# A change to a kernel

A Trainium2 kernel in Tile. Each change is traced through the code before it is run; then its result is given, and at the end why.

## The inputs

The reference program's inputs, by name, type and shape:

~~~text
x: float32 [2, 128, 64, 64]
L0_conv_gn_w: float32 [128]
L0_conv_gn_b: float32 [128]
L0_conv_w_qkv: float32 [384, 128]
L0_conv_b_qkv: float32 [384]
L0_conv_w_proj: float32 [128, 128]
L0_conv_b_proj: float32 [128]
L1_ffn_sigma: float32 [16]
L1_ffn_phi: float32 [4096, 16]
L1_ffn_M_u: float32 [4, 3, 128, 128]
L1_ffn_M_phi_plus: float32 [4, 16, 128, 128]
L1_ffn_M_phi_minus: float32 [4, 16, 128, 128]
L1_ffn_log_weights: float32 [4]
L1_ffn_gumbel: float32 [4]
~~~

## The kernel

This version passes the check below. Parts that the changes do not touch are left out, as marked.

~~~python
from contextlib import ExitStack
import numpy as np
import concourse.bacc as bacc
import concourse.bass as bass
import concourse.tile as tile
from concourse import mybir
from concourse._compat import with_exitstack
from concourse.bass_utils import run_bass_kernel_spmd
from concourse.masks import make_identity
F32 = mybir.dt.float32
F16 = mybir.dt.float16
BF16 = mybir.dt.bfloat16
AF = mybir.ActivationFunctionType
ALU = mybir.AluOpType
AX = mybir.AxisListType
P = 128
B, C, HH, WW = 2, 128, 64, 64
L = HH * WW
NH = 4
CH = C // NH
NT = L // P
NQ = L // 512
HALF = L // 2
GT = 3
BESIDE, DONE = (1, 5, 9), (2, 4, 6, 8)
NJ = HALF // P
NG = 32
NK = 16
NU = 3
NBR = 4
NI = 32
BP = NI // 2
NF = P
NW = NF // 4
NDI = 2 * BP - 1
TROW = NDI * NK
DROWS = 2 * BP + 1
WC = 4
NCH = NW // WC
QK_SCALE = 256.0
SCORE_SCALE = QK_SCALE**-2
MAX_SCORE = 9.5
NV = 3
SHIFT2 = 64.0
@with_exitstack
def conv_attn_hybrid(ctx: ExitStack, tc: tile.TileContext, io):
    nc = tc.nc
    const = ctx.enter_context(tc.tile_pool(name="const", bufs=1))
    dram = ctx.enter_context(tc.tile_pool(name="dram", bufs=1, space=bass.MemoryType.DRAM))
    ident = const.tile([P, P], F32, name="ident")
    make_identity(nc, ident)
    gmat = const.tile([P, P], F32, name="gmat")
    nc.sync.dma_start(gmat, io["gmat"])
    gnw = const.tile([P, 2], F32, name="gnw")
    nc.sync.dma_start(gnw, io["gn"])
    bp = const.tile([P, C], F32, name="bp")
    nc.gpsimd.dma_start(bp, io["bp"].partition_broadcast(P))
    neg_half = const.tile([P, NT], F32, name="neg_half")
    nc.gpsimd.memset(neg_half, -0.5)
    nshift = const.tile([P, 1], F32, name="nshift")
    nc.gpsimd.memset(nshift, -SHIFT2)
    bound = const.tile([1, B, NH], F32, name="bound")
    def rstd_of(out, var, scale, eps, n):
        nc.vector.tensor_scalar(out, var, scale, eps, ALU.mult, ALU.add)
        nc.gpsimd.tensor_tensor(out, out, neg_half[:, :n], ALU.pow)
    def pool(stack, name, bufs=1, **kw):
        return stack.enter_context(tc.tile_pool(name=name, bufs=bufs, reuse_waits="tile", **kw))
    def banks(stack):
        psum = pool(stack, "psum", 2, space=bass.MemoryType.PSUM)
        return psum, lambda name: psum.tile([P, 512], F32, tag="ms", name=name)
    def chain(*parts):
        for p in parts:
            yield from p
    def group_norm(b, bank, p1, px):
        xi = px.tile([P, L], F32, tag="a", name=f"xi{b}")
        xn = px.tile([P, L], F32, tag="b", name=f"xn{b}")
        st = p1.tile([P, NQ, 6], F32, tag="gst", name=f"gst{b}")
        yield xn
        for i in range(NQ):
            cols = bass.ts(i, 512)
            (nc.sync if i % 2 else nc.gpsimd).dma_start(xi[:, cols], io["x"][b][:, cols])
        for i in range(NQ):
            nc.vector.bn_stats(st[:, i, :], xi[:, bass.ts(i, 512)])
        mv = p1.tile([P, 2], F32, tag="gmv", name=f"gmv{b}")
        nc.vector.bn_aggr(mv, st)
        yield
        yield
        pm = bank(f"gn_mean{b}")
        nc.tensor.matmul(pm[:, 0:1], gmat, mv[:, 0:1], start=True, stop=True)
        g = p1.tile([P, 6], F32, tag="gg", name=f"gg{b}")
        mean, dev, var, rstd, sc, bi = (g[:, i : i + 1] for i in range(6))
        nc.vector.tensor_copy(mean, pm[:, 0:1])
        nc.vector.tensor_tensor(dev, mv[:, 0:1], mean, ALU.subtract)
        nc.vector.tensor_tensor(dev, dev, dev, ALU.mult)
        nc.vector.tensor_tensor(var, dev, mv[:, 1:2], ALU.add)
        yield
        pv = bank(f"gn_var{b}")
        nc.tensor.matmul(pv[:, 0:1], gmat, var, start=True, stop=True)
        n = float(NG * L)
        rstd_of(rstd, pv[:, 0:1], n / (n - 1.0), 1e-6, 1)
        nc.vector.tensor_tensor(sc, rstd, gnw[:, 0:1], ALU.mult)
        nc.vector.tensor_tensor(bi, mean, sc, ALU.mult)
        nc.vector.tensor_tensor(bi, gnw[:, 1:2], bi, ALU.subtract)
        xb = xi.rearrange("p (j i) -> p i j", i=NI)
        for i in range(NQ):
            nc.vector.tensor_scalar(
                xn[:, bass.ts(i, 512)].rearrange("p (i j) -> p i j", j=P),
                xb[:, 4 * i : 4 * i + 4, :],
                sc,
                bi,
                ALU.mult,
                ALU.add,
            )
        yield
    def to_tokens(b, tok, xn, bank):
        for i in range(NQ):
            pt = bank(f"xT{b}_{i}").rearrange("p (t c) -> p t c", c=C)
            for t in range(4):
                nc.tensor.transpose(pt[:, t, :], xn[:, bass.ts(4 * i + t, P)], ident)
            nc.vector.tensor_tensor(
                tok[b][:, 4 * i : 4 * i + 4, :],
                pt,
                bp.unsqueeze(1).to_broadcast([P, 4, C]),
                ALU.add,
            )
            yield
    def layer0(tok, px, beside_last):
        with ExitStack() as l0:
            p1 = pool(l0, "l0_1")
            p2 = pool(l0, "l0_2", 2)
            psum = pool(l0, "l0_psum", 2, space=bass.MemoryType.PSUM)
            def bank(name):
                return psum.tile([P, 512], F32, tag="ms", name=name, bufs=1)
            running = False
            def product(*args, **kw):
                i = nc.tensor.matmul(*args, **kw)
                if running:
                    tc.keep_in_program_order(i)
            wqk = p1.tile([P, 2, P], F32, name="wqk")
            nc.scalar.dma_start(wqk, io["wqk"])
            bqk = p1.tile([P, 2, 2], F32, name="bqk")
            nc.scalar.dma_start(bqk, io["bqk"])
            wv = p1.tile([P, C], F32, name="wv")
            nc.scalar.dma_start(wv, io["wv"])
            bv = p1.tile([P, C], F32, name="bv")
            nc.gpsimd.dma_start(bv, io["bv"].partition_broadcast(P))
            wp = p1.tile([P, C], F32, name="wp")
            nc.scalar.dma_start(wp, io["wpT"])
            heads = p1.tile([P, 2], F32, name="heads")
            nc.scalar.dma_start(heads, io["heads"])
            def prepare(b, pr, xn):
                u = f"{b}_{pr}"
                qs = p2.tile([P, 2, L], F16, tag="qs", name=f"qs{u}")
                ks = p2.tile([P, 2, L], F16, tag="ks", name=f"ks{u}")
                v = p2.tile([P, NT, 2, NV * CH + 1], BF16, tag="v", name=f"v{u}")
                size = p2.tile([P, NQ], F32, tag="size", name=f"size{u}")
                def rotate(i, hi, lo):
                    cols = bass.ts(i, 512)
                    tab = p2.tile([P, 2, 512], F32, tag="tab", name=f"tab{u}_{i}")
                    nc.gpsimd.dma_start(tab, io["rot"][pr][:, :, cols])
                    pa = bank(f"pa{u}_{i}")
                    product(pa, wqk[:, pr, :], xn[:, cols], start=True, stop=True)
                    t1 = p2.tile([P, 512], F32, tag="t1", name=f"t1{u}_{i}", bufs=1)
                    nc.vector.stream_shuffle(t1, pa, [c ^ 1 for c in range(32)])
                    t0 = p2.tile([P, 512], F32, tag="t0", name=f"t0{u}_{i}", bufs=1)
                    for part, t in enumerate((pa, t1)):
                        nc.vector.scalar_tensor_tensor(
                            (t0, t1)[part], t, bqk[:, pr, part : part + 1], tab[:, part, :], ALU.add, ALU.mult
                        )
                    nc.vector.tensor_tensor(t0, t0, t1, ALU.add)
                    nc.vector.tensor_reduce(
                        size[:, i : i + 1], t0, AX.X, ALU.max, apply_absolute_value=True
                    )
                    (nc.scalar.copy if (b, pr) == (0, 0) else nc.vector.tensor_copy)(hi, t0)
                    nc.vector.tensor_tensor(lo, t0, hi, ALU.subtract)
                    yield
                def values(i):
                    pv = bank(f"pv{u}_{i}")[:, : 2 * 2 * CH].rearrange("p (t g c) -> p t g c", g=2, c=CH)
                    for t in range(2):
                        product(
                            pv[:, t, :, :],
                            xn[:, bass.ts(2 * i + t, P)],
                            wv[:, 2 * CH * pr : 2 * CH * pr + 2 * CH],
                            start=True,
                            stop=True,
                        )
                    bvb = bv[:, 2 * CH * pr : 2 * CH * pr + 2 * CH].rearrange("p (g c) -> p g c", g=2)
                    left = p2.tile([P, 2, 2, CH], F32, tag="left", name=f"left{u}_{i}", bufs=1)
                    nc.vector.tensor_tensor(left, pv, bvb.unsqueeze(1).to_broadcast([P, 2, 2, CH]), ALU.add)
                    for n in range(NV):
                        dst = v[:, 2 * i : 2 * i + 2, :, CH * n : CH * n + CH]
                        nc.vector.tensor_copy(dst, left)
                        if n + 1 < NV:
                            nc.vector.tensor_tensor(left, left, dst, ALU.subtract)
                    yield
                def steps():
                    nc.gpsimd.memset(v[:, :, :, NV * CH :], 1.0)
                    for i2 in range(NQ // 2):
                        term = [
                            p2.tile([P, 1024], F16, tag=f"term{n}", name=f"term{n}{u}_{i2}") for n in range(2)
                        ]
                        for h in range(2):
                            yield from rotate(2 * i2 + h, *(x[:, bass.ts(h, 512)] for x in term))
                        for s, stack in enumerate((qs, ks)):
                            for g in range(2):
                                for r in range(4):
                                    src = term[r // 2 if s else r % 2]
                                    at = 64 * s + CH * g
                                    nc.sync.dma_start(
                                        stack[CH * r : CH * r + CH, g, bass.ts(i2, 1024)],
                                        src[at : at + CH, :],
                                    )
                        for h in range(4):
                            yield from values(4 * i2 + h)
                    top = p2.tile([P, 1], F32, tag="top", name=f"top{u}")
                    nc.vector.reduce_max(top, size, axis=AX.X)
                    keys = p2.tile([64, 1], F32, tag="keys", name=f"keys{u}")
                    nc.sync.dma_start(keys, top[64:, :])
                    yield
                    nc.vector.tensor_tensor(keys, keys, top[:64, :], ALU.mult)
                    yield
                    pk = bank(f"bound{u}")
                    nc.tensor.matmul(pk[0:1, 0:2], keys, heads[:64, :], start=True, stop=True)
                    nc.vector.tensor_copy(bound[:, b, 2 * pr : 2 * pr + 2], pk[0:1, 0:2])
                    yield
                return qs, ks, v, steps()
            ao = [None, None]
            def divide(b, h, c, accs):
                u = f"{b}_{h}_{c}"
                if h == 0 and c == 0:
                    ao[b] = p1.tile([P, L], F32, tag="ao", name=f"ao{b}")
                rows = slice(CH * h, CH * h + CH)
                own = ao[b][rows, bass.ts(c, 1024)]
                terms = [accs[CH * n : CH * n + CH, :] for n in range(NV)]
                rec = p2.tile([CH, 1024 // CH], F32, tag="rec", name=f"rec{u}")
                nc.sync.dma_start(rec, accs[NV * CH :, :].rearrange("o (r s) -> o r s", r=CH))
                nc.vector.tensor_tensor(own, terms[0], terms[1], ALU.add)
                yield
                nc.vector.tensor_tensor(own, own, terms[2], ALU.add)
                nc.vector.reciprocal(rec, rec)
                back = dram.tile([CH, 1024 // CH], F32, tag="rec", name=f"back{u}", bufs=4)
                nc.sync.dma_start(back, rec)
                yield
                times = accs[:CH, :]
                nc.sync.dma_start(times, back.rearrange("r s -> (r s)").partition_broadcast(CH))
                yield
                nc.vector.tensor_tensor(own, own, times, ALU.mult)
                yield
            def project(b, c):
                for i in range(4 * c, 4 * c + 4):
                    po = bank(f"po{b}_{i}")[:, : 2 * C].rearrange("p (t c) -> p t c", c=C)
                    for t in range(2):
                        product(po[:, t, :], ao[b][:, bass.ts(2 * i + t, P)], wp, start=True, stop=True)
                    dst = tok[b][:, 2 * i : 2 * i + 2, :]
                    nc.vector.tensor_tensor(dst, po, dst, ALU.add)
                    yield
            done = iter(())
            units = [(b, pr) for b in range(B) for pr in range(2)]
            norm = group_norm(0, bank, p1, px)
            xn = next(norm)
            for _ in norm:
                pass
            qs, ks, v, steps = prepare(0, 0, xn)
            for _ in steps:
                pass
            beside = to_tokens(0, tok, xn, bank)
            pending = []
            accs = None
            def weigh(acc, g, tiles, v, e):
                for n, t in enumerate(tiles):
                    product(
                        acc[: NV * CH + 1, :], v[:, t, g, :], e[:, n, :], start=(t == 0), stop=(t == NT - 1)
                    )
            def close(b, h, i, acc):
                nonlocal done, accs
                c, half = divmod(i, 2)
                if half == 0:
                    accs = p2.tile([NV * CH + 1, 1024], F32, tag="accs", name=f"accs{b}_{h}_{c}", bufs=1)
                nc.vector.tensor_copy(accs[:, bass.ts(half, 512)], acc[: NV * CH + 1, :])
                if half:
                    done = chain(done, divide(b, h, c, accs), project(b, c) if h == NH - 1 else ())
            def late():
                work, end = pending.pop(0)
                weigh(*work)
                if end is not None:
                    close(*end)
            running = True
            groups = [range(t, min(t + GT, NT)) for t in range(0, NT, GT)]
            for n, (b, pr) in enumerate(units):
                if n + 1 < len(units):
                    nxt = units[n + 1]
                    if nxt[1] == 0:
                        norm = group_norm(nxt[0], bank, p1, px)
                        xn = next(norm)
                        after = prepare(*nxt, xn)
                        beside = chain(beside, norm, after[3])
                    else:
                        after = prepare(*nxt, xn)
                        beside = chain(beside, after[3])
                else:
                    beside = beside_last(bank)
                for g in range(2):
                    for i in range(NQ):
                        acc = psum.tile([P, 512], F32, tag="acc", name=f"acc{b}_{pr}_{g}_{i}", bufs=1)
                        for m, tiles in enumerate(groups):
                            ps = psum.tile([P, GT, 512], F32, tag="st", name=f"s{b}_{pr}_{g}_{i}_{m}")
                            for k, t in enumerate(tiles):
                                product(
                                    ps[:, k, :],
                                    ks[:, g, bass.ts(t, P)],
                                    qs[:, g, bass.ts(i, 512)],
                                    start=True,
                                    stop=True,
                                )
                            e = p2.tile([P, GT, 512], F16, tag="e", name=f"e{b}_{pr}_{g}_{i}_{m}", bufs=3)
                            own = slice(0, len(tiles))
                            nc.scalar.activation(e[:, own, :], ps[:, own, :], AF.Exp, scale=SCORE_SCALE)
                            if len(pending) == 2:
                                late()
                            end = (b, 2 * pr + g, i, acc) if m + 1 == len(groups) else None
                            pending.append(((acc, g, tiles, v, e), end))
                            if m in BESIDE:
                                next(beside, None)
                            elif m in DONE:
                                next(done, None)
                if n + 1 < len(units):
                    for _ in beside:
                        pass
                    qs, ks, v, _ = after
                    beside = to_tokens(nxt[0], tok, xn, bank) if nxt[1] == 0 else iter(())
            while pending:
                late()
            for _ in chain(done, beside):
                pass
    def layer0_any(tok, px, beside_last):
        with ExitStack() as l0:
            psum, bank = banks(l0)
            p1 = pool(l0, "l0_1")
            p2 = pool(l0, "l0_2", 2)
            p3 = pool(l0, "l0_3", 3)
            def pair_bank(name):
                return psum.tile([P, 2, 512], F32, tag="st", name=name)
            def acc_bank(name):
                return psum.tile([P, 2, 512], F32, tag="acc", name=name, bufs=1)[:, 0, :]
            wqk = p1.tile([P, 2, 2, 2, P], F32, name="wqk")
            nc.scalar.dma_start(wqk, io["wqk_any"])
            bqk = p1.tile([P, 2, 2, 2], F32, name="bqk")
            nc.scalar.dma_start(bqk, io["bqk_any"])
            wv = p1.tile([P, C], F32, name="wv")
            nc.scalar.dma_start(wv, io["wv"])
            wp = p1.tile([2 * CH, 2, C], F32, name="wp")
            nc.scalar.dma_start(wp, io["wp"])
            bv = p1.tile([P, C], F32, name="bv")
            nc.gpsimd.dma_start(bv, io["bv"].partition_broadcast(P))
            ones = p1.tile([P, CH], F32, name="ones")
            nc.gpsimd.memset(ones, 1.0)
            def normed(b):
                steps = group_norm(b, bank, p1, px)
                xn = next(steps)
                for _ in steps:
                    pass
                for _ in to_tokens(b, tok, xn, bank):
                    pass
                return xn
            qz = [p1.tile([P, L], F32, name=f"qz{g}") for g in range(2)]
            for q in qz:
                nc.gpsimd.memset(q, 0.0)
            def keys_values(b, pr, xi):
                u = f"{b}_{pr}"
                k = p2.tile([P, L], F32, tag="k", name=f"k{u}")
                v = p2.tile([P, NT, 2, CH + 1], F32, tag="v", name=f"v{u}")
                def steps():
                    for i in range(NQ):
                        cols = bass.ts(i, 512)
                        t1, pa, tab = rotary_parts(b, pr, 1, i, xi)
                        nc.vector.scalar_tensor_tensor(
                            k[:, cols], pa, bqk[:, 1, pr, 0:1], tab[:, 0, :], ALU.add, ALU.mult
                        )
                        nc.gpsimd.tensor_tensor(k[:, cols], k[:, cols], t1, ALU.add)
                        yield
                    nc.gpsimd.memset(v[:, :, :, CH:], 1.0)
                    bvb = bv[:, 64 * pr : 64 * pr + 64].rearrange("p (g c) -> p g c", g=2)
                    for i in range(NT // 8):
                        pv = bank(f"pv{u}_{i}").rearrange("p (t g c) -> p t g c", g=2, c=CH)
                        for t in range(8):
                            nc.tensor.matmul(
                                pv[:, t, :, :],
                                xi[:, bass.ts(8 * i + t, P)],
                                wv[:, 64 * pr : 64 * pr + 64],
                                start=True,
                                stop=True,
                            )
                        nc.vector.tensor_tensor(
                            v[:, 8 * i : 8 * i + 8, :, 0:CH],
                            pv,
                            bvb.unsqueeze(1).to_broadcast([P, 8, 2, CH]),
                            ALU.add,
                        )
                        yield
                return k, v, steps()
            def rotary_parts(b, pr, s, i, xi):
                u = f"{b}_{pr}_{s}_{i}"
                cols = bass.ts(i, 512)
                tab = p2.tile([P, 2, 512], F32, tag="tab", name=f"tab{u}")
# ... lines 405 to 409 left out
                t1 = p2.tile([P, 512], F32, tag="t1", name=f"t1{u}")
# ... lines 411 to 413 left out
                return t1, pa, tab
            def queries(b, pr, i, xi):
                cols = bass.ts(i, 512)
                t1, pa, tab = rotary_parts(b, pr, 0, i, xi)
                for g in range(2):
                    rows = slice(64 * g, 64 * g + CH)
                    dst = qz[g][rows, cols]
                    nc.vector.scalar_tensor_tensor(
                        dst, pa[rows, :], bqk[rows, 0, pr, 0:1], tab[rows, 0, :], ALU.add, ALU.mult
                    )
                    nc.gpsimd.tensor_tensor(dst, dst, t1[rows, :], ALU.add)
                    nc.gpsimd.memset(qz[g][64 * g + CH : 64 * g + CH + 1, cols], 0.0)
            def row_maxima(b, pr, k):
                u = f"{b}_{pr}"
                part = p2.tile([P, 2, NT, NQ], F32, tag="part", name=f"part{u}")
# ... lines 429 to 436 left out
                neg = p2.tile([P, 2, NT], F32, tag="neg", name=f"neg{u}")
# ... lines 438 to 440 left out
                negT = p2.tile([2 * NT, P], F32, tag="negT", name=f"negT{u}")
# ... lines 442 to 448 left out
            def attend(b, pr, k, v, chunk_read, beside):
                u = f"{b}_{pr}"
                def finish(i, accs):
                    back = bank(f"rec{u}_{i}")
                    ao = p2.tile([2 * CH, 512], F32, tag="ao", name=f"ao{u}_{i}")
# ... lines 454 to 463 left out
                def weigh(acc, t, e):
                    for g in range(2):
                        nc.tensor.matmul(
                            acc[64 * g : 64 * g + CH + 1, :],
                            v[:, t, g, :],
                            e[:, g, :],
                            start=(t == 0),
                            stop=(t == NT - 1),
                        )
                done = None
                for i in range(NQ):
                    acc = acc_bank(f"acc{u}_{i}")
                    late = None
                    for t in range(NT):
# ... lines 478 to 482 left out
                        e = p3.tile([P, 2, 512], F32, tag="e", name=f"e{u}_{i}_{t}")
# ... lines 484 to 493 left out
                    accs = p2.tile([P, 512], F32, tag="accs", name=f"accs{u}_{i}")
# ... lines 495 to 521 left out
    tables = dram.tile([NF, 2, 2, 2 * TROW], F32, name="tables")
    rows = [dram.tile([2, DROWS, NF, C], F32, name=f"rows{b}") for b in range(B)]
    base = [dram.tile([C, NI, P], F32, name=f"base{b}") for b in range(B)]
    def layer_stats(p, src, u, eps=1e-5):
        mv = p.tile([P, NT, 2], F32, tag="lmv", name=f"lmv{u}", bufs=1)
        rs = p.tile([P, NT], F32, tag="lrs", name=f"lrs{u}", bufs=1)
        yield mv, rs
        for t in range(NT):
            st = p.tile([P, 6], F32, tag="lst", name=f"lst{u}_{t}", bufs=2)
            nc.vector.bn_stats(st, src[:, t, :])
            nc.vector.bn_aggr(mv[:, t, :], st)
            if t % 4 == 3:
                yield
        rstd_of(rs, mv[:, :, 1], 1.0, eps, NT)
        yield
    def normed(dst, src, stats, t):
        mv, rs = stats
        nc.vector.tensor_scalar(dst, src, mv[:, t, 0:1], rs[:, t : t + 1], ALU.subtract, ALU.mult)
    def weighted_sum(dst, src, w):
        nc.vector.tensor_scalar(dst, src[:, 0], w[:, 0:1], None, ALU.mult)
        for i in range(1, NBR):
            nc.vector.scalar_tensor_tensor(dst, src[:, i], w[:, i : i + 1], dst, ALU.mult, ALU.add)
    def network(layer0):
        with ExitStack() as st:
            layers(st, layer0)
    def layers(st, layer0):
        psum_a, right0, right1, right2 = (st.enter_context(ExitStack()) for _ in range(4))
        tok = [None, pool(right0, "tok1", side="right").tile([P, NI, C], F32, name="tok1")]
        tok[0] = pool(right1, "tok0", side="right").tile([P, NI, C], F32, name="tok0")
        px = pool(right2, "px", side="right")
        def normalise(b, p, ytag, yttag, bank):
            y = p.tile([P, NT, C], F32, tag=ytag, name=f"y{b}")
            yT = p.tile([P, L], F32, tag=yttag, name=f"yT{b}")
            def steps():
                stats = layer_stats(p, tok[b], f"a{b}")
                mv = next(stats)
                yield from stats
                for i in range(NQ):
                    for t in range(4 * i, 4 * i + 4):
                        normed(y[:, t, :], tok[b][:, t, :], mv, t)
                    yield
                    pt = bank(f"yT{b}_{i}")
                    for t in range(4):
                        nc.tensor.transpose(pt[:, bass.ts(t, P)], y[:, 4 * i + t, :], ident)
                    nc.vector.tensor_copy(yT[:, bass.ts(i, 512)], pt)
                    yield
            return y, yT, steps()
        ys = [None, None]
        def beside_last(bank):
            *ys[0], steps = normalise(0, px, "a", "b", bank)
            yield from steps
        layer0(tok, px, beside_last)
        psum, bank = banks(psum_a)
        ffw = pool(st, "ffw")
        mx = ffw.tile([P, NK, 2, C], F32, name="mx")
        gw = ffw.tile([P, 2, P], F32, name="gw")
        fw = ffw.tile([P, 4, NF], F32, name="fw")
        nc.sync.dma_start(fw, io["fw"])
        mu = ffw.tile([P, NU, C], F32, name="mu")
        mask = ffw.tile([P, P], F32, name="mask")
        pi = [pool(st, "ff_in0", 2), None]
        def filters(p):
            phi = p.tile([P, 2, TROW], F32, name="phi")
            nc.sync.dma_start(phi, io["phi"])
            yield
            for s in range(2):
                tb = p.tile([P, 2, 2 * TROW], F32, tag="tb", name=f"tb{s}")
# ... lines 589 to 600 left out
        def branch_weights(p):
            lg = p.tile([P, 2, NBR], F32, name="lg")
            nc.gpsimd.dma_start(lg[:, 0, :], io["log_weights"].partition_broadcast(P))
            nc.gpsimd.dma_start(lg[:, 1, :], io["gumbel"].partition_broadcast(P))
            z = p.tile([P, NBR], F32, name="z")
            nc.vector.tensor_tensor(z, lg[:, 0, :], lg[:, 1, :], ALU.add)
            zm = p.tile([P, 1], F32, name="zm")
            nc.vector.tensor_reduce(zm, z, AX.X, ALU.max, negate=True)
            zs = p.tile([P, 1], F32, name="zs")
            soft = p.tile([P, NBR], F32, name="soft")
# ... lines 611 to 613 left out
            sm = p.tile([P, 1], F32, name="sm")
            nc.vector.reduce_max(sm, soft, axis=AX.X)
            top = p.tile([P, NBR], F32, name="top")
            nc.vector.tensor_scalar(top, soft, sm, None, ALU.is_equal)
            free = p.tile([P, NBR], F32, name="free")
# ... lines 619 to 624 left out
            wbr = p.tile([P, NBR], F32, name="wbr")
            nc.vector.tensor_tensor(wbr, top, soft, ALU.subtract)
            nc.vector.tensor_tensor(wbr, wbr, soft, ALU.add)
            ends = p.tile([P, NBR, P], F32, name="ends")
# ... lines 629 to 631 left out
        def matrices(p):
            wbr = branch_weights(p)
            mu_raw = p.tile([P, NBR, NU, C], F32, tag="raw", name="mu_raw")
# ... lines 635 to 638 left out
            sig = p.tile([P, NK], F32, name="sig")
            nc.gpsimd.dma_start(sig, io["sigma"].partition_broadcast(P))
            quarter = p.tile([P, NK], F32, name="quarter")
            nc.gpsimd.memset(quarter, 0.25)
            nc.gpsimd.tensor_tensor(sig, sig, quarter, ALU.pow)
            coef = p.tile([P, NK, NBR], F32, name="coef")
# ... lines 645 to 647 left out
            for k in range(NK):
                raw = p.tile([P, NBR, 2, C], F32, tag="raw", name=f"raw{k}")
# ... lines 650 to 652 left out
                pm = p.tile([P, 2, C], F32, tag="pm", name=f"pm{k}")
# ... lines 654 to 657 left out
        def attend(b, p, y, yT, beside):
            den = p.tile([P, NT, NQ], F32, tag="den", name=f"den{b}")
            oT = p.tile([P, NQ, 512], F32, tag="oT", name=f"oT{b}")
            def scores(j, i, e, h):
                ps = psum.tile([P, 2, 512], F32, tag="st", name=f"y{b}_{j}_{i}_{h}")
                for q in range(2):
                    t = 4 * j + 2 * h + q
                    nc.tensor.matmul(
                        ps[:, q, :], yT[:, bass.ts(t, P)], yT[:, bass.ts(i, 512)], start=True, stop=True
                    )
                for q in range(2):
                    t = 4 * j + 2 * h + q
                    nc.scalar.activation(
                        e[:, 2 * h + q, :], ps[:, q, :], AF.Exp, bias=nshift, accum_out=den[:, t, i : i + 1]
                    )
            def turn(j, i, e, u):
                pt = bank(f"eT{b}_{j}_{i}_{u}")
                for t in range(4):
                    nc.tensor.transpose(pt[:, bass.ts(t, P)], e[:, t, bass.ts(u, P)], ident)
                eT = p.tile([P, 512], F32, tag="eT", name=f"eT{b}_{j}_{i}_{u}", bufs=5)
                nc.scalar.activation(eT, pt, AF.Copy, accum_out=den[:, 4 * i + u, j : j + 1])
                return eT
            def weigh(acc, first, es, start, stop):
                for t, e in enumerate(es):
                    nc.tensor.matmul(
                        acc, y[:, first + t, :], e, start=(start and t == 0), stop=(stop and t == len(es) - 1)
                    )
            def close(j, acc):
                fin = p.tile([P, 512], F32, tag="fin", name=f"fin{b}_{j}")
                if j:
                    nc.vector.tensor_tensor(fin, acc[:, 0, :], oT[:, j, :], ALU.add)
                else:
                    nc.vector.tensor_copy(fin, acc[:, 0, :])
                rden = p.tile([P, 4], F32, tag="rden", name=f"rden{b}_{j}")
                nc.vector.reduce_sum(rden, den[:, 4 * j : 4 * j + 4, :], axis=AX.X)
                nc.vector.reciprocal(rden, rden)
                pt = bank(f"o{b}_{j}")
                for t in range(4):
                    nc.tensor.transpose(pt[:, bass.ts(t, P)], fin[:, bass.ts(t, P)], ident)
                for t in range(4):
                    dst = tok[b][:, 4 * j + t, :]
                    nc.vector.scalar_tensor_tensor(
                        dst, pt[:, bass.ts(t, P)], rden[:, t : t + 1], dst, ALU.mult, ALU.add
                    )
# ... lines 702 to 717 left out
            for j in range(NQ):
                acc = psum.tile([P, 2, 512], F32, tag="acc", name=f"oacc{b}_{j}", bufs=1)
                for i in range(j, NQ):
                    e = p.tile([P, 4, 512], F32, tag="e", name=f"ey{b}_{j}_{i}", bufs=2)
# ... lines 722 to 736 left out
        def feed(b, p, bank):
# ... lines 738 to 741 left out
            def taps(i, uT):
                oc = p.tile([P, 4, P], F32, tag="oc", name=f"oc{b}_{i}", bufs=1)
# ... lines 744 to 757 left out
            for i in range(NQ):
                un = p.tile([P, 4, C], F32, tag="un", name=f"un{b}_{i}")
# ... lines 760 to 762 left out
                for c in range(2):
                    uh = p.tile([P, 4, C], F32, tag="uh", name=f"uh{b}_{i}_{c}")
# ... lines 765 to 772 left out
                uT = p.tile([P, 6, P], F32, tag="uT0" if i == 0 else "uT", name=f"uT{b}_{i}", bufs=1 if i == 0 else 2)
# ... lines 774 to 785 left out
            ul = p.tile([P, 2, C], F32, tag="ul", name=f"ul{b}", bufs=1)
# ... lines 787 to 818 left out
        def ordered(instruction):
            return tc.keep_in_program_order(instruction)
        def one_bank(name):
            return pc.tile([P, 512], F32, tag="bk", name=name)
        STREAM = {(0, 0): 0, (0, 1): 2, (1, 0): 1, (1, 1): 0}
        FIRST = (0, BP + 1, BP)
        def chunk(b, ro, ch, s):
            u = f"{b}_{ro}_{ch}_{s}"
            tt = pi[s].tile([P, WC, 2 * BP * NK], F32, tag="tt", name=f"tt{u}")
            ut = pi[s].tile([P, WC, C], F32, tag="ut", name=f"ut{u}")
# ... lines 829 to 843 left out
        def convolve(u, tt, ut, x):
            for w in range(WC):
                for g2 in range(2):
                    pu = pc.tile([P, 2, 512], F32, tag="cv", name=f"cv{u}_{w}_{g2}", bufs=3)
# ... lines 848 to 856 left out
        def mix(ch, s, x, acc, oh):
            for k in range(NK):
                ordered(
                    nc.tensor.matmul(
                        acc, mx[:, k, s, :], x[:, k, :], start=(s == 0 and k == 0), stop=(s == 1 and k == NK - 1)
                    )
                )
                if (k + 1) % (NK // WC) == 0 and k + 1 < NK:
                    yield
            if s == 1:
                (nc.scalar.copy if ch % 2 else nc.vector.tensor_copy)(oh[:, bass.ts(ch, 512)], acc)
            yield
        def back(b, ro, oh, outs, p):
# ... lines 870 to 873 left out
            if ro == 0:
                outs[b] = p.tile([P, L], F32, tag="out", name=f"out{b}", bufs=1)
            outr = outs[b].rearrange("p (j q r) -> p r q j", q=BP, r=2)
            for p4 in range(BP // 4):
                u = f"{b}_{ro}_{p4}"
                had = p.tile([P, 4, P], F32, tag="had", name=f"had{u}")
                nc.sync.dma_start(had, baser[:, ro, 4 * p4 : 4 * p4 + 4, :])
                v = p.tile([P, 2, 4, C], F32, tag="v", name=f"v{u}")
# ... lines 882 to 899 left out
        beside = feed(1, late_pool, one_bank)
        for b in range(B):
            for ro in range(2):
                oh = po.tile([P, L], F32, tag="oh", name=f"oh{b}_{ro}")
                for ch in range(NCH):
                    acc = pc.tile([P, 512], F32, tag="acc", name=f"m{b}_{ro}_{ch}")
                    for s in range(2):
                        u = f"{b}_{ro}_{ch}_{s}"
                        tt, ut = chunk(b, ro, ch, s)
                        x = px.tile([P, NK, WC * 4 * 2 * BP], F32, tag="x", name=f"x{u}")
# ... lines 910 to 920 left out
        for _ in chain(late, beside):
            pass
    network(layer0)
    most = const.tile([1, 1], F32, name="most")
    nc.vector.tensor_reduce(most, bound.rearrange("o b h -> o (b h)"), AX.X, ALU.max)
    bad = const.tile([1, 1], F32, name="bad")
    nc.vector.tensor_scalar(bad, most, MAX_SCORE / SCORE_SCALE, None, ALU.is_le)
    nc.vector.tensor_scalar(bad, bad, -1.0, 1.0, ALU.mult, ALU.add)
    flag = const.tile([1, 1], mybir.dt.int32, name="flag")
# ... lines 930 to 933 left out
def _rotary():
# ... lines 935 to 942 left out
    cos = np.repeat(np.cos(freqs), 2, axis=1).T
    scale = 1.0 / np.sqrt(np.sqrt(CH))
    sign = np.where(np.arange(C) % 2 == 0, -1.0, 1.0)[:, None]
    tab = np.zeros((2, P, 2, L), np.float32)
    for h in range(NH):
        pr, g = divmod(h, 2)
        own = slice(CH * h, CH * h + CH)
        tab[pr, 64 * g : 64 * g + CH, 0] = cos[own] * scale
        tab[pr, 64 * g : 64 * g + CH, 1] = (sin * sign)[own] * scale
        tab[pr, 64 * g + CH, 0] = 1.0
    both = np.stack([cos * scale, sin * sign * scale], axis=1) * QK_SCALE
    both = both.reshape(2, 1, 2 * CH, 2, L).repeat(2, axis=1).reshape(2, P, 2, L)
    order = (NI * np.arange(P) + np.arange(NI)[:, None]).ravel()
    return both.astype(np.float32)[..., order], tab[..., order]
def _filters(phi):
    lag = BP * np.arange(P)[:, None] + BP - 1 - np.arange(NDI)
    rows = np.zeros((BP + HALF, 2, NK), np.float32)
    rows[BP:] = phi.reshape(HALF, 2, NK)
    return rows[BP + lag].transpose(0, 2, 1, 3).reshape(P, 2, TROW)
def _transforms():
    w, j = np.arange(NF), np.arange(P)
    def turn(n):
        theta = np.pi * ((2 * w + 1) * n % (4 * NF)) / (2 * NF)
        return [np.cos(theta), -np.sin(theta)]
    fw = np.stack(turn(j[:, None]) + turn(j[:, None] + 1), axis=1)
    gw = np.stack(turn(j[:, None]), axis=1).transpose(2, 1, 0) / NF
    gw = gw.reshape(4, NW, 2, P).swapaxes(0, 1).reshape(NF, 2, P)
    return {"fw": fw.astype(np.float32), "gw": gw.astype(np.float32)}
def _layouts(a):
    w, bias = a["L0_conv_w_qkv"], a["L0_conv_b_qkv"]
    wqk = np.zeros((P, 2, 2, 2, P), np.float32)
    bqk = np.zeros((P, 2, 2, 2), np.float32)
    for s in range(2):
        for h in range(NH):
            pr, g = divmod(h, 2)
            rows = slice(64 * g, 64 * g + CH)
            for sw in range(2):
                ch = C * s + (CH * h + np.arange(CH) ^ sw)
                wqk[:, s, pr, sw, rows] = w[ch].T
                bqk[rows, s, pr, sw] = bias[ch]
            if s == 1:
                bqk[64 * g + CH, s, pr, 0] = 1.0
    pairs = np.arange(C).reshape(2, 1, 2 * CH) + C * np.arange(2)[:, None]
    pairs = pairs.reshape(2, P)
    both = np.stack([pairs, pairs ^ 1], axis=1)
    heads = np.kron(np.eye(2), np.ones((CH, 1)))
    rot, rot_any = _rotary()
    wp = a["L0_conv_w_proj"].T.reshape(2, 2 * CH, C).transpose(1, 0, 2)
    out = {
        "x": a["x"].reshape(B, C, L),
        "gmat": np.kron(np.full((NG, NG), 1.0 / NG), np.eye(C // NG)).astype(np.float32),
        "gn": np.stack([a["L0_conv_gn_w"], a["L0_conv_gn_b"]], axis=1),
        "wqk": w[pairs].transpose(2, 0, 1),
        "bqk": bias[both].transpose(2, 0, 1),
        "wqk_any": wqk,
        "bqk_any": bqk,
        "wv": w[2 * C :].T,
        "bv": bias[2 * C :],
        "wp": wp,
        "wpT": a["L0_conv_w_proj"].T,
        "heads": np.tile(heads, (2, 1)).astype(np.float32),
        "bp": a["L0_conv_b_proj"],
        "rot": rot,
        "rot_any": rot_any,
        "sigma": a["L1_ffn_sigma"],
# ... lines 1008 to 1015 left out
    }
    return {n: np.ascontiguousarray(v) for n, v in out.items()}
def kernel(**inputs):
    arrays = _layouts({n: np.asarray(v) for n, v in inputs.items()})
    nc = bacc.Bacc("TRN2", target_bir_lowering=False, num_devices=1)
    io = {
        n: nc.dram_tensor(f"in_{n}", v.shape, mybir.dt.from_np(v.dtype), kind="ExternalInput").ap()
        for n, v in arrays.items()
    }
    io["out"] = nc.dram_tensor("out", (B, C, L), F32, kind="ExternalOutput").ap()
    with tile.TileContext(nc) as tc:
        conv_attn_hybrid(tc, io)
    r = run_bass_kernel_spmd(nc, [{f"in_{n}": v for n, v in arrays.items()}], core_ids=[0])
    return r.results[0]["out"].reshape(B, C, HH, WW)
~~~

## The check

Each version is built for the chip and then run in the instruction-level simulator with its race detector on. The run must end, and the outputs must be finite and agree with the reference within bounds. A version can fail by a data race, a semaphore race, a deadlock, NaN or inf, wrong values, a read of memory that it has not written, or a refusal by the build. The simulator fills memory that was never written with NaN and refuses most reads of bytes that still belong to an earlier tile. Tile gives a tile its slot at its first write; tiles of one tag take their slots in the order in which the code first writes them, while other ready work may be reordered; a deadlock over slots is found when the kernel is built.

## Change 1, to the kernel above

~~~diff
--- before.py
+++ after.py
@@ -78,9 +78,13 @@
         yield xn
         for i in range(NQ):
             cols = bass.ts(i, 512)
-            (nc.sync if i % 2 else nc.gpsimd).dma_start(xi[:, cols], io["x"][b][:, cols])
+            load = (nc.sync if i % 2 else nc.gpsimd).dma_start(xi[:, cols], io["x"][b][:, cols])
+            if b:
+                tc.keep_in_program_order(load)
         for i in range(NQ):
-            nc.vector.bn_stats(st[:, i, :], xi[:, bass.ts(i, 512)])
+            stats = nc.vector.bn_stats(st[:, i, :], xi[:, bass.ts(i, 512)])
+            if b:
+                tc.keep_in_program_order(stats)
         mv = p1.tile([P, 2], F32, tag="gmv", name=f"gmv{b}")
         nc.vector.bn_aggr(mv, st)
         yield
@@ -103,14 +107,12 @@
         nc.vector.tensor_tensor(bi, gnw[:, 1:2], bi, ALU.subtract)
         xb = xi.rearrange("p (j i) -> p i j", i=NI)
         for i in range(NQ):
-            nc.vector.tensor_scalar(
-                xn[:, bass.ts(i, 512)].rearrange("p (i j) -> p i j", j=P),
-                xb[:, 4 * i : 4 * i + 4, :],
-                sc,
-                bi,
-                ALU.mult,
-                ALU.add,
-            )
+            dst = xn[:, bass.ts(i, 512)].rearrange("p (i j) -> p i j", j=P)
+            src = xb[:, 4 * i : 4 * i + 4, :]
+            if b == 0 and i >= NQ // 2:
+                nc.scalar.activation(dst, src, AF.Identity, bias=bi, scale=sc)
+            else:
+                nc.vector.tensor_scalar(dst, src, sc, bi, ALU.mult, ALU.add)
         yield
     def to_tokens(b, tok, xn, bank):
         for i in range(NQ):
@@ -131,13 +133,12 @@
             psum = pool(l0, "l0_psum", 2, space=bass.MemoryType.PSUM)
             def bank(name):
                 return psum.tile([P, 512], F32, tag="ms", name=name, bufs=1)
-            running = False
             def product(*args, **kw):
-                i = nc.tensor.matmul(*args, **kw)
-                if running:
-                    tc.keep_in_program_order(i)
+                tc.keep_in_program_order(nc.tensor.matmul(*args, **kw))
             wqk = p1.tile([P, 2, P], F32, name="wqk")
-            nc.scalar.dma_start(wqk, io["wqk"])
+            nc.scalar.dma_start(wqk, io["wqk"][:, :2])
+            partner = p2.tile([P, P], F32, tag="accs", name="partner", bufs=1)
+            nc.scalar.dma_start(partner, io["wqk"][:, 2])
             bqk = p1.tile([P, 2, 2], F32, name="bqk")
             nc.scalar.dma_start(bqk, io["bqk"])
             wv = p1.tile([P, C], F32, name="wv")
@@ -154,64 +155,79 @@
                 ks = p2.tile([P, 2, L], F16, tag="ks", name=f"ks{u}")
                 v = p2.tile([P, NT, 2, NV * CH + 1], BF16, tag="v", name=f"v{u}")
                 size = p2.tile([P, NQ], F32, tag="size", name=f"size{u}")
-                def rotate(i, hi, lo):
+                first = (b, pr) == (0, 0)
+                def rotate(i, hi, lo, bank):
                     cols = bass.ts(i, 512)
                     tab = p2.tile([P, 2, 512], F32, tag="tab", name=f"tab{u}_{i}")
-                    nc.gpsimd.dma_start(tab, io["rot"][pr][:, :, cols])
+                    (nc.sync if first else nc.gpsimd).dma_start(tab, io["rot"][pr][:, :, cols])
+                    t = [p2.tile([P, 512], F32, tag=f"t{n}", name=f"t{n}{u}_{i}", bufs=1) for n in range(2)]
                     pa = bank(f"pa{u}_{i}")
                     product(pa, wqk[:, pr, :], xn[:, cols], start=True, stop=True)
-                    t1 = p2.tile([P, 512], F32, tag="t1", name=f"t1{u}_{i}", bufs=1)
-                    nc.vector.stream_shuffle(t1, pa, [c ^ 1 for c in range(32)])
-                    t0 = p2.tile([P, 512], F32, tag="t0", name=f"t0{u}_{i}", bufs=1)
-                    for part, t in enumerate((pa, t1)):
+                    if first:
+                        other = bank(f"pb{u}_{i}")
+                        product(other, partner, xn[:, cols], start=True, stop=True)
+                    else:
+                        other = t[1]
+                        nc.vector.stream_shuffle(other, pa, [c ^ 1 for c in range(32)])
+                    for n, src in enumerate((pa, other)):
                         nc.vector.scalar_tensor_tensor(
-                            (t0, t1)[part], t, bqk[:, pr, part : part + 1], tab[:, part, :], ALU.add, ALU.mult
+                            t[n], src, bqk[:, pr, n : n + 1], tab[:, n, :], ALU.add, ALU.mult
                         )
-                    nc.vector.tensor_tensor(t0, t0, t1, ALU.add)
+                    nc.vector.tensor_tensor(t[0], t[0], t[1], ALU.add)
+                    (nc.scalar.copy if first else nc.vector.tensor_copy)(hi, t[0])
+                    nc.vector.tensor_tensor(lo, t[0], hi, ALU.subtract)
                     nc.vector.tensor_reduce(
-                        size[:, i : i + 1], t0, AX.X, ALU.max, apply_absolute_value=True
+                        size[:, i : i + 1], t[0], AX.X, ALU.max, apply_absolute_value=True
                     )
-                    (nc.scalar.copy if (b, pr) == (0, 0) else nc.vector.tensor_copy)(hi, t0)
-                    nc.vector.tensor_tensor(lo, t0, hi, ALU.subtract)
-                    yield
-                def values(i):
-                    pv = bank(f"pv{u}_{i}")[:, : 2 * 2 * CH].rearrange("p (t g c) -> p t g c", g=2, c=CH)
-                    for t in range(2):
+                    yield
+                def values(at, n, bank):
+                    pv = bank(f"pv{u}_{at}")[:, : 2 * CH * n].rearrange("p (t g c) -> p t g c", g=2, c=CH)
+                    for t in range(n):
                         product(
                             pv[:, t, :, :],
-                            xn[:, bass.ts(2 * i + t, P)],
+                            xn[:, bass.ts(at + t, P)],
                             wv[:, 2 * CH * pr : 2 * CH * pr + 2 * CH],
                             start=True,
                             stop=True,
                         )
                     bvb = bv[:, 2 * CH * pr : 2 * CH * pr + 2 * CH].rearrange("p (g c) -> p g c", g=2)
-                    left = p2.tile([P, 2, 2, CH], F32, tag="left", name=f"left{u}_{i}", bufs=1)
-                    nc.vector.tensor_tensor(left, pv, bvb.unsqueeze(1).to_broadcast([P, 2, 2, CH]), ALU.add)
-                    for n in range(NV):
-                        dst = v[:, 2 * i : 2 * i + 2, :, CH * n : CH * n + CH]
-                        nc.vector.tensor_copy(dst, left)
-                        if n + 1 < NV:
-                            nc.vector.tensor_tensor(left, left, dst, ALU.subtract)
-                    yield
+                    left = p2.tile([P, n, 2, CH], F32, tag="left", name=f"left{u}_{at}", bufs=1)
+                    nc.vector.tensor_tensor(left, pv, bvb.unsqueeze(1).to_broadcast([P, n, 2, CH]), ALU.add)
+                    for k in range(NV):
+                        dst = v[:, at : at + n, :, CH * k : CH * k + CH]
+                        (nc.scalar.copy if first else nc.vector.tensor_copy)(dst, left)
+                        if k + 1 < NV:
+                            (nc.gpsimd if first else nc.vector).tensor_tensor(left, left, dst, ALU.subtract)
+                    yield
+                def stacks(i2, term):
+                    for s, stack in enumerate((qs, ks)):
+                        for g in range(2):
+                            for r in range(4):
+                                src = term[r // 2 if s else r % 2]
+                                at = 64 * s + CH * g
+                                (nc.gpsimd if first and s == 0 else nc.sync).dma_start(
+                                    stack[CH * r : CH * r + CH, g, bass.ts(i2, 1024)],
+                                    src[at : at + CH, :],
+                                )
+                def terms(i2):
+                    return [p2.tile([P, 1024], F16, tag=f"term{n}", name=f"term{n}{u}_{i2}") for n in range(2)]
                 def steps():
                     nc.gpsimd.memset(v[:, :, :, NV * CH :], 1.0)
                     for i2 in range(NQ // 2):
-                        term = [
-                            p2.tile([P, 1024], F16, tag=f"term{n}", name=f"term{n}{u}_{i2}") for n in range(2)
-                        ]
+                        term = terms(i2)
                         for h in range(2):
-                            yield from rotate(2 * i2 + h, *(x[:, bass.ts(h, 512)] for x in term))
-                        for s, stack in enumerate((qs, ks)):
-                            for g in range(2):
-                                for r in range(4):
-                                    src = term[r // 2 if s else r % 2]
-                                    at = 64 * s + CH * g
-                                    nc.sync.dma_start(
-                                        stack[CH * r : CH * r + CH, g, bass.ts(i2, 1024)],
-                                        src[at : at + CH, :],
-                                    )
-                        for h in range(4):
-                            yield from values(4 * i2 + h)
+                            halves = [x[:, bass.ts(h, 512)] for x in term]
+                            if first:
+                                ps = psum.tile([P, GT, 512], F32, tag="st", name=f"first{i2}_{h}")
+                                parts = iter(range(GT))
+                                yield from rotate(2 * i2 + h, *halves, lambda name: ps[:, next(parts), :])
+                                yield from values(8 * i2 + 4 * h, 4, lambda name: ps[:, next(parts), :])
+                            else:
+                                yield from rotate(2 * i2 + h, *halves, bank)
+                        stacks(i2, term)
+                        if not first:
+                            for t in range(0, 8, 2):
+                                yield from values(8 * i2 + t, 2, bank)
                     top = p2.tile([P, 1], F32, tag="top", name=f"top{u}")
                     nc.vector.reduce_max(top, size, axis=AX.X)
                     keys = p2.tile([64, 1], F32, tag="keys", name=f"keys{u}")
@@ -261,11 +277,10 @@
             for _ in norm:
                 pass
             qs, ks, v, steps = prepare(0, 0, xn)
-            for _ in steps:
-                pass
-            beside = to_tokens(0, tok, xn, bank)
+            beside = chain(steps, to_tokens(0, tok, xn, bank))
             pending = []
             accs = None
+            started = 0
             def weigh(acc, g, tiles, v, e):
                 for n, t in enumerate(tiles):
                     product(
@@ -284,7 +299,6 @@
                 weigh(*work)
                 if end is not None:
                     close(*end)
-            running = True
             groups = [range(t, min(t + GT, NT)) for t in range(0, NT, GT)]
             for n, (b, pr) in enumerate(units):
                 if n + 1 < len(units):
@@ -303,6 +317,9 @@
                     for i in range(NQ):
                         acc = psum.tile([P, 512], F32, tag="acc", name=f"acc{b}_{pr}_{g}_{i}", bufs=1)
                         for m, tiles in enumerate(groups):
+                            while started < min(4 * (tiles[-1] // 8) + 8, 16):
+                                next(beside)
+                                started += 1
                             ps = psum.tile([P, GT, 512], F32, tag="st", name=f"s{b}_{pr}_{g}_{i}_{m}")
                             for k, t in enumerate(tiles):
                                 product(
@@ -319,7 +336,7 @@
                                 late()
                             end = (b, 2 * pr + g, i, acc) if m + 1 == len(groups) else None
                             pending.append(((acc, g, tiles, v, e), end))
-                            if m in BESIDE:
+                            if m in BESIDE and (n, g, i) != (0, 0, 0):
                                 next(beside, None)
                             elif m in DONE:
                                 next(done, None)
@@ -992,7 +1009,7 @@
         "x": a["x"].reshape(B, C, L),
         "gmat": np.kron(np.full((NG, NG), 1.0 / NG), np.eye(C // NG)).astype(np.float32),
         "gn": np.stack([a["L0_conv_gn_w"], a["L0_conv_gn_b"]], axis=1),
-        "wqk": w[pairs].transpose(2, 0, 1),
+        "wqk": w[np.concatenate([pairs, pairs[:1] ^ 1])].transpose(2, 0, 1),
         "bqk": bias[both].transpose(2, 0, 1),
         "wqk_any": wqk,
         "bqk_any": bqk,
~~~

### Trace

1. The diff, hunk by hunk.
 - group_norm loads and `bn_stats`: pinned with `keep_in_program_order` when b is 1; tiles xi, gst.
 - group_norm affine: for b == 0, column blocks 4..7 move to `nc.scalar.activation(... AF.Identity, bias=bi, scale=sc)`; xn, xi.
 - `product`: always pinned. New `partner` [128,128] F32 in tag "accs"; `wqk` loads two of three slabs.
 - `rotate`: for the first unit, a second matmul replaces the shuffle; tags t0, t1, tab; banks passed in.
 - `values(at, n, bank)`: n is 4 for the first unit, 2 otherwise; tag left; copies and subtractions move to scalar and gpsimd.
 - `stacks`, `terms`: split out; the first unit takes "st" PSUM tiles; qs copies go to gpsimd.
 - Main: the first `steps` is no longer drained but chained into `beside`; a counter `started` advances it; BESIDE is skipped at (0,0,0).
 - `_layouts`: wqk gains a third slab.

2. Affine on the scalar engine. `dst` is xn[:, 512i:512i+512] seen as [128,4,128]; `src` is xb[:, 4i:4i+4, :], the same shape. For i=0 and i=3 the vector engine writes; for i=4 and i=7 the scalar engine does. The Trainium skill's ScalarE page gives func(scale*in+bias) with [128,1] pointer operands; `sc` and `bi` are [128,1] slices of g, written just above. The product plus bias equals the old mult/add. Legal, and the values match.

3. Third slab. `pairs` is (2,128); `pairs[:1] ^ 1` is (1,128); the concatenation is (3,128), and w[...] transposed gives (C,3,128). `io["wqk"][:, :2]` fits [P,2,P] and `[:, 2]` fits [P,P]. The partner product gives channels pairs^1 for pr=0, without bias; `bqk[:, pr, 1]` holds the bias of those channels. The old shuffle yielded the same rows. Nothing is lost there.

4. Does sharing "accs" between `partner` and the accumulators block? Partner is written before any accumulator. Its last reader is the rotate at i2=3, h=1. The first `accs` is written in `close(0,0,0,...)`, called from `late` after that query block's last group was queued, two groups later. By then all eight first-unit rotates have been traced. The slot can be freed; no cycle. [128,128] F32 takes 512 bytes against 4096, so no growth.

5. PSUM of the first unit. "st" has two buffers of three banks, "ms" one and "acc" one: 6+1+1 = 8. Each `first{i2}_{h}` takes parts 0 (pa), 1 (pb), 2 (pv), so `iter(range(GT))` is consumed exactly. `pv` is 2*32*4 = 256 columns of one bank. Each rotate/values pair uses two `next` calls, and the counter's targets 8, 12, 16 are even, so no `first` tile is left half used when a score tile is allocated.

6. GpSimd `tensor_tensor(left, left, dst, ALU.subtract)`: left and v are SBUF tiles, so the rule that GpSimd has no PSUM port is kept. The scalar copies read left and write v. qs copies on gpsimd are plain F16 to F16, without cast. All are ordinary tile accesses that Tile orders.

7. Does the pinned group_norm(1) stall? xi1 needs tag "a", whose earlier tile was last read by the affine of b=0. xn1 needs "b", read by to_tokens(0) and prepare(0,1); both are drained by `for _ in beside` at the end of n=0, before group_norm(1) is chained in and stepped. All earlier users precede in program order, so this closes.

8. Is every ks column traced as written before the score products read it? Count the yields. For `first`, each h has `yield from rotate` (1) and `yield from values` (1), so four per i2. `stacks(i2, term)` stands after the h loop, so it runs only when the generator resumes from the fourth yield. Thus stacks(0) runs in call 5, stacks(1) in call 9, stacks(2) in call 13, stacks(3) in call 17.

9. Now the counter, `started < min(4 * (tiles[-1] // 8) + 8, 16)`, at n=0, g=0, i=0.
 - m=0, tiles 0..2: target 8. stacks(0) has run; ks columns 0..1023 and query columns 0..511 are written.
 - m=1, tiles 3..5: target 8; within 0..1023.
 - m=2, tiles 6..8: target 12. stacks(1) ran in call 9; tile 8 starts at column 1024. Covered.
 - m=5, tiles 15..17: 17//8 = 2, target 16. stacks(2) ran in call 13; tile 16 starts at 2048. Covered.
 - m=7, tiles 21..23: ends at column 3071. Covered.
 - m=8, tiles 24..26: 26//8 = 3, 4*3+8 = 20, capped to 16. No call is made.

10. Could another line supply call 17 before m=8? BESIDE is guarded by `(n, g, i) != (0, 0, 0)`, so m=1, 5 and 9 do not advance it here. DONE advances `done`, an empty iterator. `late()` calls `weigh` and `close`, neither touching `beside`. `prepare(0,1)` only builds a generator. The `for _ in beside` drain comes after all g and i. So call 17 first happens at i=1, m=1.

11. The consequence. At m=8, `ks[:, g, bass.ts(24, P)]` reads columns 3072..3199, g=0. Only stacks(3) writes `bass.ts(3, 1024)` = 3072..4095 of ks. That write is later in program order, so Tile sees a write after the read and orders it behind; nothing makes the read wait. m=9 and m=10 read the rest, through 4095. This is the first ks tile of the first p2 slots and no earlier line writes those bytes. v is not the problem: call 16 has traced values for tiles 28..31. Query columns for later i are written by i=1, m=1.

12. Can the builder or a cycle fail earlier? The late stacks(3) writes wait on earlier products and on the copies and subtractions that write `term`, and none of these wait on them, so no cycle follows. No operand was found illegal.

13. Weighing. The only fault found is certain on every schedule: three groups of the first query block read ks columns 3072..4095 before stacks(3) has been traced. The other changes close by their own lines. The forecast is a failure by reading memory never written.

Verdict before the run: it reads memory that it has not written, or goes out of bounds (chance of passing: 4 in 100).

### Result

The version read memory that it had not written, or went out of bounds.

~~~text
RuntimeError: Attempt to read data for sbuf tensor ks0_0_159 (id: 28) accessed memory that's uninitialized
~~~

## Trying a fix

Steps 8 to 11 found this fault. The message's `ks0_0_159` is the first unit's `ks`, whose columns 3072 to 4095 only `stacks(3)` writes, in call 17. The cap of 16 in the `started` loop stops one call short; a repair must supply that call before m=8.

~~~diff
--- before.py
+++ after.py
@@ -318,5 +318,5 @@
                         acc = psum.tile([P, 512], F32, tag="acc", name=f"acc{b}_{pr}_{g}_{i}", bufs=1)
                         for m, tiles in enumerate(groups):
-                            while started < min(4 * (tiles[-1] // 8) + 8, 16):
+                            while started < min(4 * (tiles[-1] // 8) + 8, 17):
                                 next(beside)
                                 started += 1
~~~

At m=8 the uncapped target is 20, so the cap of 17 makes call 17, which traces `stacks(3)` before the products of tiles 24 to 26. Earlier targets stay 8, 12 and 16. Call 17 then traces only `top` and the `keys` copy, with no PSUM tile, and `steps` has 19 yields, so `next(beside)` cannot run dry. The remaining risk is a value or ordering fault that the unwritten read hid; none is visible. Chance of passing: 88 in 100.

The patched version passed the check.

The pass confirms the fault's place and that no second fault hid behind it in this check; the patched version was not run on a chip. The patch cures the order: call 17 traces `stacks(3)` before the products of m=8, which then wait for the copies they need. It gives up no part of the change; `top` and the `keys` copy are only traced earlier, in that same call. Supplying call 17 is not the only possible repair, as the try has it: `stacks(i2, term)` placed between the `rotate` and the `values` of h=1 would put the last write in call 16.

## Why change 1 failed

A read must stand after the write of its bytes in program order, since Tile orders accesses as the code traces them; the message shows that a read of the first unit's `ks` met bytes not yet written. Before the change, `for _ in steps:` drained the generator before any score product was traced. A chip would be harmed: the code feeds leftover bytes into scores that reach the output (not run).

The trace in hindsight. Steps 8 to 11 decided it, and they hold: call 17 against a cap of 16, with the guard closing the other path. The patched version keeps `partner` in tag "accs", the scalar affine, the `first` PSUM tiles, the GpSimd subtraction and the pinned group_norm, so its pass settles steps 2 to 7 for the check, not for the chip. The even targets of step 5 gain an odd one, 17, which is harmless because that call allocates no `first` tile. No second fault was named, and the deciding steps rest on no left-out lines.

To carry over. When a drained generator is instead advanced by a counted number of `next` calls, count which call runs each write, and check for every chunk that the calls made before its first read, with any cap on the counter, include that call.
